# A change to a kernel

A Trainium2 kernel in raw Bass. Each change is traced through the code before it is run; then its result is given, and at the end why.

## The inputs

The reference program's inputs, by name, type and shape:

~~~text
x: float32 [4, 512, 512]
ctx_512: float32 [4, 512, 128]
mask_SxS2_bk1: bool [512, 512]
mask_BxS2_bf0: bool [4, 512]
g_xattn: float32 [1]
g_ffn: float32 [1]
L0_xattn_Wq: float32 [128, 128]
L0_xattn_bq: float32 [128]
L0_xattn_Wk: float32 [128, 128]
L0_xattn_bk: float32 [128]
L0_ffn_w_gate: float32 [2048, 512]
L0_ffn_w_up: float32 [2048, 512]
L0_ffn_w_down: float32 [512, 2048]
~~~

## The kernel

This version passes the check below. Parts that the changes do not touch are left out, as marked.

~~~python
from contextlib import ExitStack
import numpy as np
import concourse.bass as bass
from concourse import mybir
F32 = mybir.dt.float32
F16 = mybir.dt.float16
BF16 = mybir.dt.bfloat16
U8 = mybir.dt.uint8
ALU = mybir.AluOpType
ACT = mybir.ActivationFunctionType
AX = mybir.AxisListType
P = 128
B, S, D = 4, 512, 512
H = 128
I = 2048
TILES = S // P
T = B * TILES
KD = D // P
KI = I // P
NC = I // 512
CH = KD * 512
NH = 4
WARM = 8
EPS_LN = 1e-5
EPS_Q = 1e-5
QMAX = 127.0
LOW = 1536.0
ROUND = 1.5 * 2.0 ** 23
MAGIC = ROUND + float(0x6600)
MASKED = -1.5e35
NEG = -3.4028234663852886e38
SCALING = float(H) ** -0.5
GROUPS = [(0, 2), (2, 4), (4, 8), (8, 12), (12, 16)]
def group_of(t):
    return t // 2 if t < 4 else t // 4 + 1
def pair(p):
    return 2 * p, 2 * p + 2
def flamingo_block(nc, x, ctxT, attn_mask, pad_mask, gains, wqT, wkT, biases, w_gate, w_up, w_down, out):
    stack = ExitStack()
    with stack:
        def sb(name, shape, dt=F32):
            return stack.enter_context(nc.sbuf_tensor(name, shape, dt))
        def pb(name, shape, dt=F32):
            return stack.enter_context(nc.psum_tensor(name, shape, dt))
        def sem(name):
            return stack.enter_context(nc.semaphore(name))
        stage_a = sb("stage_a", [P, NC, CH])
        stage_b = sb("stage_b", [P, NC, CH])
        gate_w = sb("gate_w", [P, NC, KD, 512], BF16)
        up_w = sb("up_w", [P, NC, KD, 512], BF16)
        down_w = sb("down_w", [P, NC, KD, 512], BF16)
        abs_part = sb("abs_part", [P, 3, NC])
        wscale = sb("wscale", [P, 3])
        winv = sb("winv", [P, 3])
# ... lines 55 to 115 left out
        pD = pb("pD", [P, 512])
        pA = pb("pA", [P, 512])
        pT16 = [p[:, :].bitcast(F16).rearrange("p (k t) -> p k t", t=P) for p in pT]
        pA16 = pA[:, :].bitcast(F16).rearrange("p (k t) -> p k t", t=P)
        first_banks = [pA, pT[0], pT[1], pU[0]]
        x23 = stage_b[:, 0:2, :].rearrange("p n (j d) -> p (n j) d", d=D)
        def xt(t):
            return x01[:, t, :] if t < 2 * TILES else x23[:, t - 2 * TILES, :]
# ... lines 124 to 129 left out
        x_loaded = [sem(f"x_loaded{g}") for g in range(len(GROUPS))]
        w_loaded = [sem(f"w_loaded{n}") for n in range(3 * NC)]
        stored = sem("stored")
        consts = sem("consts")
# ... lines 134 to 139 left out
        wsum_done = sem("wsum_done")
        wsum_read = sem("wsum_read")
        wscale_done = sem("wscale_done")
        winv_done = sem("winv_done")
# ... lines 144 to 152 left out
        q_ready = sem("q_ready")
        k_ready = sem("k_ready")
        stats1_part = sem("stats1_part")
        stats1_done = sem("stats1_done")
# ... lines 157 to 159 left out
        score_done = sem("score_done")
        scored = sem("scored")
        masked = sem("masked")
        negb_ready = sem("negb_ready")
# ... lines 164 to 187 left out
        xT_done = sem("xT_done")
        xqT_ready = sem("xqT_ready")
        gate_done = sem("gate_done")
        up_done = sem("up_done")
# ... lines 192 to 205 left out
        HQ_BY = ["AP" if t < TILES else "VA" if t % TILES == 1 or t == T - 1 else "AA" for t in range(T)]
        def hq_count(who, t, h):
            return "".join(HQ_BY)[:2 * t + h + 1].count(who)
# ... lines 209 to 211 left out
        ABS_BY = ["AAAA", "AVAA", "AAAA"]
        ROUND_BY = ["PPPV", "PVPP", "PPPP"]
        SIGN_BY = ["VAVA", "VVAA", "AAAA"]
        def wait_ternary(engine, m, n):
            if SIGN_BY[m][n] == "A":
                engine.wait_ge(w_ready_act, count(SIGN_BY, "A", m, n))
            else:
                engine.wait_ge(w_ready_dve, count(SIGN_BY, "V", m, n))
        def count(table, who, m, n):
            return "".join(table)[:NC * m + n + 1].count(who)
        block = stack.enter_context(nc.Block())
        @block.sync
        def _(sp):
            def load_x(g):
                t0, t1 = GROUPS[g]
                b, j0, j1 = t0 // TILES, t0 % TILES, (t1 - 1) % TILES + 1
                if b >= 2:
                    wait_ternary(sp, 1, b - 2)
                dst = x01[:, t0:t1, :] if b < 2 else x23[:, t0 - 2 * TILES:t1 - 2 * TILES, :]
                src = x[b, j0 * P:j1 * P, :].rearrange("(j p) d -> p j d", p=P)
                sp.dma_start(dst, src).then_inc(x_loaded[g], 16)
            def load_ctx(b):
                if b >= 2:
                    sp.wait_ge(k_done, b - 1)
                sp.dma_start(ctx_s[:, b % 2, :], ctxT[b]).then_inc(ctx_loaded[b], 16)
            def load_w(m, n):
                if m == 2:
                    wait_ternary(sp, 0, n)
                sp.dma_start(stages[m][:, n, :], w_dram[m][n]).then_inc(w_loaded[NC * m + n], 16)
            def store(t):
                sp.wait_ge(final_ready, t + 1)
                b, j = divmod(t, TILES)
                sp.dma_start(out[b, j * P:(j + 1) * P, :], xt(t)).then_inc(stored, 16)
# ... lines 245 to 252 left out
            load_w(0, 3)
            for n in range(NC):
                load_w(1, n)
            load_ctx(1)
            load_x(2)
            for n in range(NC):
                load_w(2, n)
            load_ctx(2)
# ... lines 261 to 267 left out
        def _(pool):
            def pad_mask_bias(b0, b1):
                pool.tensor_scalar(pad_bias[:, b0:b1, :], pad_u8[:, b0 * S:b1 * S].rearrange("p (b t) -> p b t", t=S),
                                   MASKED, 1.0, ALU.mult, ALU.mult).then_inc(bias_made, 1)
            def attn_mask_bias(j0, j1):
                pool.tensor_scalar(attn_bias[:, j0:j1, :], attn_u8[:, j0 * S:j1 * S].rearrange("p (j t) -> p j t", t=S),
                                   MASKED, 1.0, ALU.mult, ALU.mult).then_inc(bias_made, 1)
            def mask(t):
                b, j = divmod(t, TILES)
                if t >= 2:
                    pool.wait_ge(masked, t - 1)
                pool.tensor_tensor(mask_bias[:, t % 2, :], attn_bias[:, j, :], pad_bias[:, b, :], ALU.add)\
                    .then_inc(mask_ready, 1)
            def rstd(g):
                t0, t1 = GROUPS[g]
                pool.wait_ge(stats1_done, t1)
                pool.tensor_scalar(ve1[:, t0:t1], mv1[:, t0:t1, 1], EPS_LN, 1.0, ALU.add, ALU.mult)\
                    .then_inc(ve1_done, 1)
                pool.wait_ge(ve1_done, g + 1)
                pool.tensor_tensor(rstd1[:, t0:t1], ve1[:, t0:t1], halves[:, 1:2].broadcast_to([P, t1 - t0]),
                                   ALU.pow).then_inc(rstd1_ready, 1)
            def residual1(t):
                probs_t = probs[:, t % TILES, :]
                pool.wait_ge(rgate_ready, group_of(t) + 1)
                pool.tensor_scalar(probs_t, probs_t, rgate[:, t:t + 1], 1.0, ALU.mult, ALU.mult).then_inc(gated, 1)
                pool.wait_ge(gated, t - TILES + 1)
                pool.tensor_tensor(xt(t), probs_t, xt(t), ALU.add).then_inc(x2_pool, 1)
            def std2(p):
                t0, t1 = pair(p)
                pool.wait_ge(stats2_done, t1)
                pool.tensor_scalar(ve2[:, t0:t1], mv2[:, t0:t1, 1], EPS_LN, 1.0, ALU.add, ALU.mult)\
                    .then_inc(ve2_done, 1)
                pool.wait_ge(ve2_done, p + 1)
                pool.tensor_tensor(sd2[:, t0:t1], ve2[:, t0:t1], halves[:, 0:1].broadcast_to([P, 2]),
                                   ALU.pow).then_inc(std2_ready, 1)
                pool.tensor_tensor(rs2[:, t0:t1], ve2[:, t0:t1], halves[:, 1:2].broadcast_to([P, 2]),
                                   ALU.pow).then_inc(std2_ready, 1)
            def centre(t):
                pool.wait_ge(stats2_done, t + 1)
                pool.tensor_scalar(probs[:, t % TILES, :], xt(t), mv2[:, t, 0:1], -1.0, ALU.subtract, ALU.mult)\
                    .then_inc(xm_pool, 1)
            def quantise_x(t):
                pool.wait_ge(ninv1_ready, t // 2 + 1)
                pool.wait_ge(xm_pool, t - TILES + 1)
                pool.tensor_scalar(probs[:, t % TILES, :], probs[:, t % TILES, :], ninv1[:, t:t + 1], MAGIC,
                                   ALU.mult, ALU.add).then_inc(xq_pool, 1)
            def gate_scales(p):
                t0, t1 = pair(p)
                pool.wait_ge(den1_done, p + 1)
                pool.wait_ge(std2_ready, 2 * p + 2)
                pool.tensor_tensor(xs[:, t0:t1], den1[:, t0:t1], rs2[:, t0:t1], ALU.mult).then_inc(xs_done, 1)
                if p == 0:
                    pool.wait_ge(ws127_done, 1)
                pool.wait_ge(xs_done, p + 1)
                pool.tensor_scalar(act_g[:, t0:t1], xs[:, t0:t1], ws127[:, 0:1], 1.0, ALU.mult, ALU.mult)\
                    .then_inc(act_g_ready, 1)
            def up_scales(p):
                t0, t1 = pair(p)
                if p == 0:
                    pool.wait_ge(ws127_done, 2)
                pool.tensor_scalar(act_u[:, t0:t1], xs[:, t0:t1], ws127[:, 1:2], 1.0, ALU.mult, ALU.mult)\
                    .then_inc(act_u_done, 1)
                pool.wait_ge(act_u_done, p + 1)
                pool.tensor_scalar(act_e[:, t0:t1], act_u[:, t0:t1], 1.0 / EPS_Q, 1.0, ALU.mult, ALU.mult)\
                    .then_inc(act_e_ready, 1)
            def weight_round(m, n):
                pool.wait_ge(winv_done, m + 1)
                pool.tensor_scalar(stages[m][:, n, :], stages[m][:, n, :], winv[:, m:m + 1], ROUND,
                                   ALU.mult, ALU.add).then_inc(w_round_pool, 1)
            def scale_out(t):
                if t == 0:
                    pool.wait_ge(down_k_done, 1)
                pool.wait_ge(den2_done, t + 1)
                pool.tensor_scalar(out_scale[:, t:t + 1], den2[:, t:t + 1], act_u[:, t:t + 1], down_k[:, :],
                                   ALU.mult, ALU.mult).then_inc(oscale_ready, 1)
            def quantise_hidden(t, h):
                pool.wait_ge(inv2_ready, t + 1)
                part = hid[:, t % NH, h * 1024:(h + 1) * 1024]
                pool.tensor_scalar(part, part, inv2[:, t:t + 1], MAGIC, ALU.mult, ALU.add).then_inc(hq_pool, 1)
            pool.memset(ones[:, :], 1.0).then_inc(consts, 1)
            pool.memset(round_c[:, :], ROUND).then_inc(consts, 1)
            pool.memset(nround_c[:, :], -ROUND).then_inc(consts, 1)
            pool.memset(magic_c[:, :], MAGIC).then_inc(consts, 1)
            pool.memset(halves[:, 0:1], 0.5).then_inc(consts, 1)
            pool.memset(halves[:, 1:2], -0.5).then_inc(consts, 1)
            pool.memset(ident32[:, :], 0.0).then_inc(ident_made, 1)
            pool.wait_ge(ident_made, 1)
            pool.affine_select(out=ident32[:, :], in_=ident32[:, :], compare_op=ALU.not_equal, fill=1.0,
                               base=0, pattern=[[-1, P]], channel_multiplier=1).then_inc(ident_made, 1)
            pool.wait_ge(ident_made, 2)
            pool.tensor_copy(ident[:, :], ident32[:, :]).then_inc(ident_made, 1)
            pool.wait_ge(consts, 6)
            pool.wait_ge(mask_loaded, 32)
            pad_mask_bias(0, 1)
            attn_mask_bias(0, 2)
            rstd(0)
            pool.wait_ge(bias_made, 2)
            mask(0)
            mask(1)
            attn_mask_bias(2, 4)
            pad_mask_bias(1, 4)
            pool.wait_ge(bias_made, 4)
            mask(2)
            mask(3)
            rstd(1)
            std2(0)
            weight_round(0, 0)
            weight_round(0, 1)
            gate_scales(0)
            weight_round(0, 2)
            mask(4)
            mask(5)
            std2(1)
            weight_round(1, 0)
            weight_round(1, 2)
            weight_round(1, 3)
            gate_scales(1)
            up_scales(0)
            up_scales(1)
            rstd(2)
            mask(6)
            for n in range(NC):
                weight_round(2, n)
            mask(7)
            scale_out(0)
            quantise_hidden(0, 1)
            scale_out(1)
            quantise_hidden(1, 1)
            residual1(4)
            residual1(5)
            scale_out(2)
            quantise_hidden(2, 1)
            centre(4)
            centre(5)
            std2(2)
            residual1(6)
            residual1(7)
            quantise_x(4)
            quantise_x(5)
            gate_scales(2)
            up_scales(2)
            centre(6)
            centre(7)
            std2(3)
            scale_out(3)
            quantise_hidden(3, 1)
            quantise_x(6)
            quantise_x(7)
            gate_scales(3)
            up_scales(3)
            rstd(3)
            mask(8)
            mask(9)
            for t in range(TILES, T):
                s, b = t % TILES, t // TILES
                a = TILES * (b + 1)
                p = a // 2
                more = b + 1 < B
                if s == 0 and b >= 2:
                    quantise_x(t + 2)
                    quantise_x(t + 3)
                    gate_scales(t // 2 + 1)
                    up_scales(t // 2 + 1)
                if more:
                    if s == 0:
                        mask(a + 2)
                    if s == 1:
                        mask(a + 3)
                    if s == 2:
                        residual1(a)
                        residual1(a + 1)
                        residual1(a + 2)
                        centre(a)
                        residual1(a + 3)
                        centre(a + 1)
                        std2(p)
                    if s == 3:
                        quantise_x(a)
                        quantise_x(a + 1)
                        gate_scales(p)
                        up_scales(p)
# ... lines 449 to 451 left out
                        if b + 2 < B:
                            rstd(b + 3)
                            mask(a + 4)
                            mask(a + 5)
                scale_out(t)
        @block.scalar
        def _(act):
            def weight_abs(m, n):
                act.wait_ge(w_loaded[NC * m + n], 16)
                act.activation(ternary[m][:, n, :, :].rearrange("p k n -> p (k n)"), stages[m][:, n, :], ACT.Abs,
                               accum_out=abs_part[:, m, n:n + 1]).then_inc(abs_act, 1)
            def weight_sign(m, n):
                if ROUND_BY[m][n] == "P":
                    act.wait_ge(w_round_pool, count(ROUND_BY, "P", m, n))
                else:
                    act.wait_ge(w_round_dve, count(ROUND_BY, "V", m, n))
                act.activation(ternary[m][:, n, :, :].rearrange("p k n -> p (k n)"), stages[m][:, n, :], ACT.Sign,
                               bias=nround_c[:, :]).then_inc(w_ready_act, 1)
            def q_copy(b):
                act.wait_ge(q_done, b + 1)
                if b >= 2:
                    act.wait_ge(score_done, TILES * (b - 1))
                act.activation(qT[:, b % 2, :], pA[:, :], ACT.Identity, scale=SCALING, bias=bqs[:, :])\
                    .then_inc(q_ready, 1)
            def k_copy(b):
                act.wait_ge(k_done, b + 1)
                act.activation(kT[:, b % 2, :], pA[:, :], ACT.Identity, bias=bias_s[:, 1:2]).then_inc(k_ready, 1)
            def exp(t):
                act.wait_ge(negb_ready, group_of(t) + 1)
                act.activation(probs[:, t % TILES, :], probs[:, t % TILES, :], ACT.Exp, scale=rstd1[:, t:t + 1],
                               bias=negb[:, t:t + 1], accum_out=sums[:, t:t + 1]).then_inc(exp_done, 1)
            def centre(t):
                act.wait_ge(stats2_done, t + 1)
                act.activation(probs[:, t % TILES, :], xt(t), ACT.Identity, scale=-1.0,
                               bias=mv2[:, t, 0:1]).then_inc(xm_act, 1)
            def quantise_x(t):
                act.wait_ge(ninv1_ready, t // 2 + 1)
                act.activation(probs[:, t % TILES, :], probs[:, t % TILES, :], ACT.Identity,
                               scale=ninv1[:, t:t + 1], bias=magic_c[:, :]).then_inc(xq_act, 1)
            def silu(t, n):
                c = NC * t + n
                if n == 0:
                    if t % 2 == 0:
                        act.wait_ge(act_g_ready, t // 2 + 1)
                    if t >= NH:
                        act.wait_ge(hidT_done, 2 * (t - NH) + 2)
                    if t == NH - 1:
                        act.wait_ge(bias_made, 4)
                act.wait_ge(gate_done, c + 1)
                act.activation(hid[:, t % NH, n * 512:(n + 1) * 512], pG[n % 2][:, :], ACT.Silu,
                               scale=act_g[:, t:t + 1]).then_inc(silu_done, 1)
            def quantise_hidden(t, h):
                act.wait_ge(inv2_ready, t + 1)
                part = hid[:, t % NH, h * 1024:(h + 1) * 1024]
                act.activation(part, part, ACT.Identity, scale=inv2[:, t:t + 1], bias=magic_c[:, :])\
                    .then_inc(hq_act, 1)
            def copy_hiddenT(t, h):
                act.wait_ge(hidT_done, 2 * t + h + 1)
                if t:
                    act.wait_ge(down_half, 2 * (t - 1) + h + 1)
                act.activation(hidT[:, 8 * h:8 * h + 8, :], pT16[h], ACT.Copy, bias=-LOW).then_inc(hidT_ready, 1)
            act.dma_start(wq_s[:, :], wqT).then_inc(wq_loaded, 16)
            act.dma_start(bias_s[:, :], biases).then_inc(bias_loaded, 16)
            act.dma_start(wk_s[:, :], wkT).then_inc(wk_loaded, 16)
            act.dma_start(tanh_raw[:, :], gains.broadcast_to([P, 2])).then_inc(gains_loaded, 16)
            act.wait_ge(gains_loaded, 16)
            act.activation(tanh_g[:, :], tanh_raw[:, :], ACT.Tanh).then_inc(tanh_done, 1)
            act.wait_ge(bqs_done, 1)
            q_copy(0)
            k_copy(0)
            weight_abs(0, 0)
            weight_abs(0, 1)
            exp(0)
            exp(1)
            weight_abs(0, 2)
            weight_abs(0, 3)
            centre(0)
            centre(1)
            exp(2)
            exp(3)
            act.wait_ge(consts, 6)
            weight_abs(1, 0)
            quantise_x(0)
            quantise_x(1)
            weight_sign(0, 1)
            weight_abs(1, 2)
            weight_abs(1, 3)
            silu(0, 0)
            silu(0, 1)
            weight_sign(0, 3)
            centre(2)
            centre(3)
            silu(0, 2)
            silu(0, 3)
            quantise_x(2)
            quantise_x(3)
            weight_sign(1, 2)
            silu(1, 0)
            silu(1, 1)
            weight_abs(2, 0)
            silu(1, 2)
            silu(1, 3)
            weight_abs(2, 1)
            weight_sign(1, 3)
            q_copy(1)
            weight_abs(2, 2)
            k_copy(1)
            weight_abs(2, 3)
            for n in range(NC):
                silu(2, n)
            quantise_hidden(0, 0)
            for n in range(NC):
                silu(3, n)
                weight_sign(2, n)
            copy_hiddenT(0, 0)
            copy_hiddenT(0, 1)
            quantise_hidden(1, 0)
            copy_hiddenT(1, 0)
            copy_hiddenT(1, 1)
            for t in range(TILES, 2 * TILES):
                exp(t)
            quantise_hidden(2, 0)
            q_copy(2)
            copy_hiddenT(2, 0)
            k_copy(2)
            quantise_hidden(3, 0)
            for t in range(TILES, T):
                s, b = t % TILES, t // TILES
                a = TILES * (b + 1)
                more = b + 1 < B
                silu(t, 0)
                copy_hiddenT(t - 2, 1)
                if s == 3 and b + 2 < B:
                    q_copy(b + 2)
                silu(t, 1)
                if t > TILES and HQ_BY[t - 1][0] == "A":
                    quantise_hidden(t - 1, 0)
                if s == 3 and b + 2 < B:
                    k_copy(b + 2)
                silu(t, 2)
                if t > TILES:
                    quantise_hidden(t - 1, 1)
                silu(t, 3)
                copy_hiddenT(t - 1, 0)
                if s == 1 and more:
                    for j in range(TILES):
                        exp(a + j)
            copy_hiddenT(T - 2, 1)
            quantise_hidden(T - 1, 1)
            for h in range(2):
                copy_hiddenT(T - 1, h)
        @block.tensor
        def _(pe):
            def weight_sum(m):
                pe.wait_ge(abs_act, count(ABS_BY, "A", m, NC - 1))
                if "V" in ABS_BY[m]:
                    pe.wait_ge(abs_dve, count(ABS_BY, "V", m, NC - 1))
                if m:
                    pe.wait_ge(wsum_read, m)
                pe.matmul(pD[:, 0:NC], ones[:, :], abs_part[:, m, :], start=True, stop=True)\
                  .then_inc(wsum_done, 1)
            def project_q(b):
                pe.wait_ge(ctx_loaded[b], 16)
                pe.matmul(pA[:, :], wq_s[:, :], ctx_s[:, b % 2, :], start=True, stop=True).then_inc(q_done, 1)
            def project_k(b):
                pe.wait_ge(q_ready, b + 1)
                pe.matmul(pA[:, :], wk_s[:, :], ctx_s[:, b % 2, :], start=True, stop=True).then_inc(k_done, 1)
            def score(t, bank):
                b, j = divmod(t, TILES)
                pe.matmul(bank[:, :], qT[:, b % 2, j * P:(j + 1) * P], kT[:, b % 2, :], start=True, stop=True)\
                  .then_inc(score_done, 1)
            def transpose_x(p):
                if p < 2:
                    pe.wait_ge(xq_act, 2 * p + 2)
                else:
                    pe.wait_ge(xq_pool, 2 * p + 2 - TILES)
                for i in range(2):
                    halves16 = probs[:, (2 * p + i) % TILES, :].bitcast(F16)\
                        .rearrange("p (c two) -> p c two", two=2)
                    for k in range(KD):
                        ins = pe.transpose(pA16[:, KD * i + k, :], halves16[:, k * P:(k + 1) * P, 0], ident[:, :])
                ins.then_inc(xT_done, 1)
            def gate(t, n):
                c = NC * t + n
                if n == 0 and t % 2 == 0:
                    pe.wait_ge(xqT_ready, t // 2 + 1)
                if t == 0:
                    wait_ternary(pe, 0, n)
                if c >= 2:
                    pe.wait_ge(silu_done, c - 1)
                for k in range(KD):
                    ins = pe.matmul(pG[n % 2][:, :], xqT[:, t // TILES % 2, t % TILES, k, :], gate_w[:, n, k, :],
                                    start=k == 0, stop=k == KD - 1)
                ins.then_inc(gate_done, 1)
            def up(t, n):
                c = NC * t + n
                if t == 0:
                    wait_ternary(pe, 1, n)
                if c >= 2:
                    pe.wait_ge(prod_done, c - 1)
                for k in range(KD):
                    ins = pe.matmul(pU[n % 2][:, :], xqT[:, t // TILES % 2, t % TILES, k, :], up_w[:, n, k, :],
                                    start=k == 0, stop=k == KD - 1)
                ins.then_inc(up_done, 1)
            def transpose_hidden(t, h):
                halves16 = hid[:, t % NH, :].bitcast(F16).rearrange("p (c two) -> p c two", two=2)
                if HQ_BY[t][h] == "A":
                    pe.wait_ge(hq_act, hq_count("A", t, h))
                elif HQ_BY[t][h] == "V":
                    pe.wait_ge(hq_dve, hq_count("V", t, h))
                else:
                    pe.wait_ge(hq_pool, hq_count("P", t, h))
                if t:
                    pe.wait_ge(hidT_ready, 2 * t + h - 1)
                for k in range(8):
                    c0 = (8 * h + k) * P
                    ins = pe.transpose(pT16[h][:, k, :], halves16[:, c0:c0 + P, 0], ident[:, :])
                ins.then_inc(hidT_done, 1)
            def down(t, quarter):
                if t == 0:
                    wait_ternary(pe, 2, quarter)
                elif quarter == 0:
                    pe.wait_ge(final_ready, t)
                if quarter % 2 == 0:
                    pe.wait_ge(hidT_ready, 2 * t + quarter // 2 + 1)
                for k in range(4 * quarter, 4 * quarter + 4):
                    ins = pe.matmul(pD[:, :], hidT[:, k, :], down_w[:, k // KD, k % KD, :],
                                    start=k == 0, stop=k == KI - 1)
                if quarter % 2 == 1:
                    ins.then_inc(down_half, 1)
            pe.wait_ge(consts, 1)
            for _ in range(WARM):
                pe.matmul(pU[1][:, 0:P], ones[:, :], ones[:, :], start=True, stop=True)
            pe.wait_ge(wq_loaded, 16)
            project_q(0)
            pe.wait_ge(wk_loaded, 16)
            project_k(0)
            pe.wait_ge(k_ready, 1)
            for t in range(TILES):
                score(t, first_banks[t])
            pe.wait_ge(consts, 6)
            pe.wait_ge(ident_made, 3)
            pe.wait_ge(scored, 1)
            weight_sum(0)
            transpose_x(0)
            gate(0, 0)
            gate(0, 1)
            weight_sum(1)
            gate(0, 2)
            gate(0, 3)
            pe.wait_ge(xqT_ready, 1)
            transpose_x(1)
            for n in range(NC):
                gate(1, n)
                up(0, n)
            pe.wait_ge(xqT_ready, 2)
            project_q(1)
            gate(2, 0)
            up(1, 0)
            project_k(1)
            gate(2, 1)
            up(1, 1)
            weight_sum(2)
            pe.wait_ge(k_ready, 2)
            score(4, pA)
            gate(2, 2)
            up(1, 2)
            gate(2, 3)
            up(1, 3)
            pe.wait_ge(scored, 5)
            score(5, pA)
            gate(3, 0)
            up(2, 0)
            transpose_hidden(0, 0)
            gate(3, 1)
            up(2, 1)
            pe.wait_ge(scored, 6)
            score(6, pA)
            transpose_hidden(0, 1)
            gate(3, 2)
            up(2, 2)
            gate(3, 3)
            up(2, 3)
            pe.wait_ge(scored, 7)
            score(7, pA)
            up(3, 0)
            up(3, 1)
            transpose_hidden(1, 0)
            pe.wait_ge(wsum_read, 3)
            down(0, 0)
            down(0, 1)
            up(3, 2)
            down(0, 2)
            transpose_hidden(1, 1)
            down(0, 3)
            up(3, 3)
            pe.wait_ge(scored, 2 * TILES)
            project_q(2)
            down(1, 0)
            down(1, 1)
            project_k(2)
            transpose_hidden(2, 0)
            down(1, 2)
            down(1, 3)
            pe.wait_ge(k_ready, 3)
            transpose_x(2)
            transpose_hidden(2, 1)
            pe.wait_ge(xqT_ready, 3)
            transpose_x(3)
            for t in range(TILES, T):
                s, b = t % TILES, t // TILES
                a = TILES * (b + 1)
                p = a // 2
                more = b + 1 < B
                if s == 2 and more:
                    gate(t, 0)
                    up(t, 0)
                    down(t - 2, 0)
                    down(t - 2, 1)
                    gate(t, 1)
                    up(t, 1)
                    down(t - 2, 2)
                    down(t - 2, 3)
                    gate(t, 2)
                    up(t, 2)
                    transpose_hidden(t - 1, 0)
                    gate(t, 3)
                    up(t, 3)
                    transpose_hidden(t - 1, 1)
                    continue
                gate(t, 0)
                up(t, 0)
                if s == 0 and more:
                    pe.wait_ge(k_ready, b + 2)
                    pe.wait_ge(xqT_ready, 2 * b + (1 if b >= 2 else 2))
                    score(a, pA)
                if s == 1 and more:
                    pe.wait_ge(scored, a + 2)
                    score(a + 2, pA)
                if s == 3 and b + 2 < B:
                    pe.wait_ge(scored, a + TILES)
                    project_q(b + 2)
                down(t - 2, 0)
                gate(t, 1)
                up(t, 1)
                if s == 0 and b >= 2:
                    if more:
                        pe.wait_ge(scored, a + 1)
                    transpose_x(t // 2 + 1)
                if s == 3 and b + 2 < B:
                    project_k(b + 2)
                down(t - 2, 1)
                gate(t, 2)
                up(t, 2)
                if s == 0 and more:
                    pe.wait_ge(scored, a + 1)
                    pe.wait_ge(xqT_ready, 2 * b + 2)
                    score(a + 1, pA)
                if s == 1 and more:
                    pe.wait_ge(scored, a + 3)
                    score(a + 3, pA)
                transpose_hidden(t - 1, 0)
                down(t - 2, 2)
                gate(t, 3)
                up(t, 3)
                transpose_hidden(t - 1, 1)
                if s == 3 and more:
                    if b + 2 < B:
                        pe.wait_ge(k_ready, b + 3)
                    else:
                        pe.wait_ge(scored, a + TILES)
                    transpose_x(p)
                down(t - 2, 3)
            for q in range(4):
                down(T - 2, q)
            for h in range(2):
                transpose_hidden(T - 1, h)
            for q in range(4):
                down(T - 1, q)
        @block.vector
        def _(dve):
            def stats1(t0, t1):
                dve.wait_ge(x_loaded[group_of(t0)], 16)
                for t in range(t0, t1):
                    dve.bn_stats(st1[:, t, :], xt(t)).then_inc(stats1_part, 1)
                for t in range(t0, t1):
                    dve.wait_ge(stats1_part, t + 1)
                    dve.bn_aggr(mv1[:, t, :], st1[:, t, :]).then_inc(stats1_done, 1)
            def score(t, bank):
                dve.wait_ge(score_done, t + 1)
                dve.wait_ge(stats1_done, t + 1)
                if t >= TILES:
                    dve.wait_ge(xT_done, (t - TILES) // 2 + 1)
                dve.scalar_tensor_tensor(probs[:, t % TILES, :], xt(t), mv1[:, t, 0:1], bank[:, :],
                                         ALU.subtract, ALU.mult).then_inc(scored, 1)
                dve.wait_ge(scored, t + 1)
                dve.wait_ge(mask_ready, t + 1)
                dve.tensor_tensor_reduce(probs[:, t % TILES, :], probs[:, t % TILES, :], mask_bias[:, t % 2, :],
                                         1.0, NEG, ALU.add, ALU.max, mx[:, t:t + 1]).then_inc(masked, 1)
            def exp_bias(g):
                t0, t1 = GROUPS[g]
                dve.wait_ge(masked, t1)
                dve.wait_ge(rstd1_ready, g + 1)
                dve.scalar_tensor_tensor(negb[:, t0:t1], mx[:, t0:t1], -1.0, rstd1[:, t0:t1], ALU.mult, ALU.mult)\
                   .then_inc(negb_ready, 1)
            def gate_sums(g):
                t0, t1 = GROUPS[g]
                dve.wait_ge(exp_done, t1)
                dve.scalar_tensor_tensor(ssum[:, t0:t1], mx[:, t0:t1], MASKED / 2, sums[:, t0:t1],
                                         ALU.is_gt, ALU.mult).then_inc(ssum_done, 1)
                dve.wait_ge(ssum_done, g + 1)
                dve.reciprocal(rsum[:, t0:t1], ssum[:, t0:t1]).then_inc(rsum_done, 1)
                dve.wait_ge(rsum_done, g + 1)
                dve.tensor_scalar(rgate[:, t0:t1], rsum[:, t0:t1], tanh_g[:, 0:1], None, ALU.mult)\
                   .then_inc(rgate_ready, 1)
            def residual1(t):
                dve.wait_ge(rgate_ready, group_of(t) + 1)
                dve.scalar_tensor_tensor(xt(t), probs[:, t % TILES, :], rgate[:, t:t + 1], xt(t),
                                         ALU.mult, ALU.add).then_inc(x2_dve, 1)
            def stats2(t):
                if t < TILES:
                    dve.wait_ge(x2_dve, t + 1)
                else:
                    dve.wait_ge(x2_pool, t - TILES + 1)
                dve.bn_stats(st2[:, t, :], xt(t)).then_inc(stats2_part, 1)
                dve.wait_ge(stats2_part, t + 1)
                dve.bn_aggr(mv2[:, t, :], st2[:, t, :]).then_inc(stats2_done, 1)
            def absmax_x(t):
                if t < TILES:
                    dve.wait_ge(xm_act, t + 1)
                else:
                    dve.wait_ge(xm_pool, t - TILES + 1)
                dve.tensor_reduce(am1[:, t:t + 1], probs[:, t % TILES, :], AX.X, ALU.max, apply_absolute_value=True)\
                   .then_inc(am1_done, 1)
            def inverse_x(p):
                t0, t1 = pair(p)
                dve.wait_ge(am1_done, t1)
                dve.wait_ge(std2_ready, 2 * p + 1)
                dve.scalar_tensor_tensor(den1[:, t0:t1], sd2[:, t0:t1], QMAX * EPS_Q, am1[:, t0:t1],
                                         ALU.mult, ALU.add).then_inc(den1_done, 1)
                dve.wait_ge(den1_done, p + 1)
                dve.reciprocal(rec1[:, t0:t1], den1[:, t0:t1]).then_inc(rec1_done, 1)
                dve.wait_ge(rec1_done, p + 1)
                dve.tensor_scalar(ninv1[:, t0:t1], rec1[:, t0:t1], -QMAX, None, ALU.mult).then_inc(ninv1_ready, 1)
            def reciprocal_scale(p):
                t0, t1 = pair(p)
                dve.wait_ge(act_e_ready, p + 1)
                dve.reciprocal(rec_e[:, t0:t1], act_e[:, t0:t1]).then_inc(rec_e_done, 1)
            def copy_xT(p):
                b = p // 2
                dve.wait_ge(xT_done, p + 1)
                if b >= 2:
                    dve.wait_ge(up_done, NC * (TILES * (b - 2) + 2 * (p % 2) + 2))
                dve.tensor_scalar(xqT[:, b % 2, 2 * (p % 2):2 * (p % 2) + 2, :, :].rearrange("p j k t -> p (j k) t"),
                                  pA16, -LOW, None, ALU.add).then_inc(xqT_ready, 1)
            def product(t, n):
                c = NC * t + n
                dve.wait_ge(up_done, c + 1)
                dve.wait_ge(silu_done, c + 1)
                part = hid[:, t % NH, n * 512:(n + 1) * 512]
                dve.tensor_tensor(part, pU[n % 2][:, :], part, ALU.mult).then_inc(prod_done, 1)
            def absmax_hidden(t, h):
                dve.wait_ge(prod_done, NC * t + 2 * h + 2)
                dve.tensor_reduce(am2[:, t, h:h + 1], hid[:, t % NH, h * 1024:(h + 1) * 1024], AX.X, ALU.max,
                                  apply_absolute_value=True).then_inc(am2_part, 1)
            def inverse_hidden(t):
                dve.wait_ge(am2_part, 2 * t + 2)
                dve.tensor_tensor(am2m[:, t:t + 1], am2[:, t, 0:1], am2[:, t, 1:2], ALU.max).then_inc(am2_done, 1)
                dve.wait_ge(am2_done, t + 1)
                dve.wait_ge(rec_e_done, t // 2 + 1)
                dve.scalar_tensor_tensor(den2[:, t:t + 1], am2m[:, t:t + 1], 1.0 / QMAX, rec_e[:, t:t + 1],
                                         ALU.mult, ALU.add).then_inc(den2_done, 1)
                dve.wait_ge(den2_done, t + 1)
                dve.reciprocal(inv2[:, t:t + 1], den2[:, t:t + 1]).then_inc(inv2_ready, 1)
            def quantise_hidden(t, h):
                dve.wait_ge(inv2_ready, t + 1)
                part = hid[:, t % NH, h * 1024:(h + 1) * 1024]
                dve.tensor_scalar(part, part, inv2[:, t:t + 1], MAGIC, ALU.mult, ALU.add).then_inc(hq_dve, 1)
            def residual2(t):
                dve.wait_ge(down_half, 2 * t + 2)
                dve.wait_ge(oscale_ready, t + 1)
                dve.scalar_tensor_tensor(xt(t), pD[:, :], out_scale[:, t:t + 1], xt(t), ALU.mult, ALU.add)\
                   .then_inc(final_ready, 1)
            def weight_abs(m, n):
                dve.wait_ge(w_loaded[NC * m + n], 16)
                dve.tensor_reduce(abs_part[:, m, n:n + 1], stages[m][:, n, :], AX.X, ALU.add,
                                  apply_absolute_value=True).then_inc(abs_dve, 1)
            def weight_scale(m):
                dve.wait_ge(wsum_done, m + 1)
                dve.tensor_reduce(wsum[:, m:m + 1], pD[:, 0:NC], AX.X, ALU.add).then_inc(wsum_read, 1)
                dve.wait_ge(wsum_read, m + 1)
                dve.tensor_scalar(wscale[:, m:m + 1], wsum[:, m:m + 1], 1.0 / (D * I), EPS_Q, ALU.mult, ALU.add)\
                   .then_inc(wscale_done, 1)
                dve.wait_ge(wscale_done, m + 1)
                dve.reciprocal(winv[:, m:m + 1], wscale[:, m:m + 1]).then_inc(winv_done, 1)
                if m < 2:
                    dve.tensor_scalar(ws127[:, m:m + 1], wscale[:, m:m + 1], 1.0 / QMAX, None, ALU.mult)\
                       .then_inc(ws127_done, 1)
                else:
                    dve.tensor_scalar(down_k[:, :], wscale[:, 2:3], tanh_g[:, 1:2], None, ALU.mult)\
                       .then_inc(down_k_done, 1)
            def weight_round(m, n):
                dve.wait_ge(winv_done, m + 1)
                dve.tensor_scalar(stages[m][:, n, :], stages[m][:, n, :], winv[:, m:m + 1], ROUND,
                                  ALU.mult, ALU.add).then_inc(w_round_dve, 1)
            def weight_ternary(m, n):
                chunk = ternary[m][:, n, :, :].rearrange("p k n -> p (k n)")
                if ROUND_BY[m][n] == "P":
                    dve.wait_ge(w_round_pool, count(ROUND_BY, "P", m, n))
                else:
                    dve.wait_ge(w_round_dve, count(ROUND_BY, "V", m, n))
                dve.tensor_scalar(chunk, stages[m][:, n, :], ROUND, 1.0, ALU.subtract, ALU.min).then_inc(w_upper, 1)
                dve.wait_ge(w_upper, count(SIGN_BY, "V", m, n))
                dve.tensor_scalar(chunk, chunk, -1.0, None, ALU.max).then_inc(w_ready_dve, 1)
            dve.wait_ge(bias_loaded, 16)
            dve.tensor_scalar(bqs[:, :], bias_s[:, 0:1], SCALING, None, ALU.mult).then_inc(bqs_done, 1)
            stats1(0, 2)
            score(0, first_banks[0])
            score(1, first_banks[1])
            exp_bias(0)
            stats1(2, 4)
            score(2, first_banks[2])
            dve.wait_ge(tanh_done, 1)
            gate_sums(0)
            residual1(0)
            residual1(1)
            stats2(0)
            stats2(1)
            score(3, first_banks[3])
            exp_bias(1)
            absmax_x(0)
            absmax_x(1)
            inverse_x(0)
            weight_scale(0)
            weight_round(0, 3)
            weight_ternary(0, 0)
            gate_sums(1)
            copy_xT(0)
            residual1(2)
            residual1(3)
            stats2(2)
            stats2(3)
            weight_abs(1, 1)
            weight_ternary(0, 2)
            weight_scale(1)
            absmax_x(2)
            absmax_x(3)
            inverse_x(1)
            weight_round(1, 1)
            weight_ternary(1, 0)
            weight_ternary(1, 1)
            copy_xT(1)
            stats1(4, 8)
            reciprocal_scale(0)
            reciprocal_scale(1)
            product(0, 0)
            product(0, 1)
            absmax_hidden(0, 0)
            product(0, 2)
            product(0, 3)
            absmax_hidden(0, 1)
            inverse_hidden(0)
            product(1, 0)
            product(1, 1)
            weight_scale(2)
            absmax_hidden(1, 0)
            score(4, pA)
            product(1, 2)
            product(1, 3)
            absmax_hidden(1, 1)
            inverse_hidden(1)
            score(5, pA)
            product(2, 0)
            product(2, 1)
            absmax_hidden(2, 0)
            score(6, pA)
            product(2, 2)
            product(2, 3)
            absmax_hidden(2, 1)
            inverse_hidden(2)
            score(7, pA)
            exp_bias(2)
            product(3, 0)
            product(3, 1)
            absmax_hidden(3, 0)
            product(3, 2)
            gate_sums(2)
            residual2(0)
            product(3, 3)
            absmax_hidden(3, 1)
            inverse_hidden(3)
            stats2(4)
            stats2(5)
            residual2(1)
            absmax_x(4)
            absmax_x(5)
            inverse_x(2)
            stats2(6)
            stats2(7)
            copy_xT(2)
            reciprocal_scale(2)
            absmax_x(6)
            absmax_x(7)
            inverse_x(3)
            copy_xT(3)
            reciprocal_scale(3)
            stats1(8, 12)
            for t in range(TILES, T):
                s, b = t % TILES, t // TILES
                a = TILES * (b + 1)
                p = a // 2
                g = b + 2
                more = b + 1 < B
                if t > TILES:
                    residual2(t - 3)
                product(t, 0)
                if t > TILES and HQ_BY[t - 1][0] == "V":
                    quantise_hidden(t - 1, 0)
                if more:
                    if s == 0:
                        score(a, pA)
                    if s == 1:
                        score(a + 2, pA)
                    if s == 3:
                        absmax_x(a)
                        absmax_x(a + 1)
                        inverse_x(p)
                if s == 2 and more:
                    gate_sums(g)
                product(t, 1)
                absmax_hidden(t, 0)
                if s == 0 and b >= 2:
                    copy_xT(t // 2 + 1)
                    reciprocal_scale(t // 2 + 1)
                product(t, 2)
                if more:
                    if s == 0:
                        score(a + 1, pA)
                    if s == 1:
                        score(a + 3, pA)
                        exp_bias(g)
                    if s == 2:
                        stats2(a)
                        stats2(a + 1)
                    if s == 3:
                        stats2(a + 2)
                        stats2(a + 3)
                product(t, 3)
                absmax_hidden(t, 1)
                inverse_hidden(t)
                if s == 3 and more:
                    copy_xT(p)
                    reciprocal_scale(p)
                    absmax_x(a + 2)
                    absmax_x(a + 3)
                    inverse_x(p + 1)
                    if b + 2 < B:
                        stats1(a + TILES, a + 2 * TILES)
            quantise_hidden(T - 1, 0)
            for t in range(T - 3, T):
                residual2(t)
_TRANSPOSED = ("ctx_512", "L0_xattn_Wq", "L0_xattn_Wk", "L0_ffn_w_gate", "L0_ffn_w_up", "L0_ffn_w_down")
def _laid_out(inputs):
    a = {name: np.asarray(v) for name, v in inputs.items()}
    for name in _TRANSPOSED:
        a[name] = np.swapaxes(a[name], -1, -2)
    for name in ("L0_ffn_w_gate", "L0_ffn_w_up"):
        a[name] = a[name].reshape(KD, P, NC, 512).transpose(2, 1, 0, 3).reshape(NC, P, CH)
    a["L0_ffn_w_down"] = a["L0_ffn_w_down"].reshape(NC, KD, P, 512).transpose(0, 2, 1, 3).reshape(NC, P, CH)
    a["mask_SxS2_bk1"] = a["mask_SxS2_bk1"].reshape(TILES, P, S).transpose(1, 0, 2).reshape(P, TILES * S)
    a["mask_BxS2_bf0"] = a["mask_BxS2_bf0"].reshape(1, B * S)
    a["gains"] = np.stack([a["g_xattn"].reshape(1), a["g_ffn"].reshape(1)], axis=1)
    a["biases"] = np.stack([a["L0_xattn_bq"], a["L0_xattn_bk"]], axis=1)
    return a
_INS = ["x", "ctx_512", "mask_SxS2_bk1", "mask_BxS2_bf0", "gains", "L0_xattn_Wq", "L0_xattn_Wk", "biases",
        "L0_ffn_w_gate", "L0_ffn_w_up", "L0_ffn_w_down"]
def kernel(**inputs):
# ... lines 1129 to 1133 left out
    for name in _INS:
        a = np.ascontiguousarray(laid[name])
        arrays[f"in_{name}"] = a
        args.append(nc.dram_tensor(f"in_{name}", a.shape, mybir.dt.from_np(a.dtype), kind="ExternalInput").ap())
    out = nc.dram_tensor("out", (B, S, D), F32, kind="ExternalOutput").ap()
# ... lines 1139 to 1142 left out
~~~

## The check

Each version is built for the chip and then run in the instruction-level simulator with its race detector on. The run must end, and the outputs must be finite and agree with the reference within bounds. A version can fail by a data race, a semaphore race, a deadlock, NaN or inf, wrong values, a read of memory that it has not written, or a refusal by the build. The simulator fills memory that was never written with NaN and refuses most reads of bytes that still belong to an earlier tile.

## Change 1, to the kernel above

~~~diff
--- before.py
+++ after.py
@@ -386,9 +386,9 @@
             up_scales(1)
             rstd(2)
             mask(6)
+            mask(7)
             for n in range(NC):
                 weight_round(2, n)
-            mask(7)
             scale_out(0)
             quantise_hidden(0, 1)
             scale_out(1)
@@ -538,11 +538,13 @@
             weight_abs(1, 3)
             silu(0, 0)
             silu(0, 1)
+            q_copy(1)
             weight_sign(0, 3)
             centre(2)
             centre(3)
             silu(0, 2)
             silu(0, 3)
+            k_copy(1)
             quantise_x(2)
             quantise_x(3)
             weight_sign(1, 2)
@@ -551,26 +553,31 @@
             weight_abs(2, 0)
             silu(1, 2)
             silu(1, 3)
+            weight_sign(1, 3)
             weight_abs(2, 1)
-            weight_sign(1, 3)
-            q_copy(1)
             weight_abs(2, 2)
-            k_copy(1)
             weight_abs(2, 3)
-            for n in range(NC):
-                silu(2, n)
+            silu(2, 0)
+            silu(2, 1)
             quantise_hidden(0, 0)
-            for n in range(NC):
-                silu(3, n)
-                weight_sign(2, n)
+            silu(2, 2)
+            silu(2, 3)
+            silu(3, 0)
             copy_hiddenT(0, 0)
+            weight_sign(2, 0)
+            silu(3, 1)
+            weight_sign(2, 1)
+            silu(3, 2)
             copy_hiddenT(0, 1)
+            weight_sign(2, 2)
+            silu(3, 3)
             quantise_hidden(1, 0)
-            copy_hiddenT(1, 0)
-            copy_hiddenT(1, 1)
+            weight_sign(2, 3)
             for t in range(TILES, 2 * TILES):
                 exp(t)
+            copy_hiddenT(1, 0)
             quantise_hidden(2, 0)
+            copy_hiddenT(1, 1)
             q_copy(2)
             copy_hiddenT(2, 0)
             k_copy(2)
@@ -697,65 +704,70 @@
             gate(0, 0)
             gate(0, 1)
             weight_sum(1)
+            pe.wait_ge(xqT_ready, 1)
+            project_q(1)
             gate(0, 2)
             gate(0, 3)
-            pe.wait_ge(xqT_ready, 1)
+            project_k(1)
+            gate(1, 0)
+            up(0, 0)
+            gate(1, 1)
+            up(0, 1)
+            pe.wait_ge(k_ready, 2)
             transpose_x(1)
-            for n in range(NC):
-                gate(1, n)
-                up(0, n)
+            gate(1, 2)
+            up(0, 2)
             pe.wait_ge(xqT_ready, 2)
-            project_q(1)
+            score(4, pA)
+            gate(1, 3)
+            up(0, 3)
+            pe.wait_ge(scored, 5)
+            score(5, pA)
             gate(2, 0)
             up(1, 0)
-            project_k(1)
+            weight_sum(2)
             gate(2, 1)
             up(1, 1)
-            weight_sum(2)
-            pe.wait_ge(k_ready, 2)
-            score(4, pA)
+            pe.wait_ge(scored, 6)
+            score(6, pA)
             gate(2, 2)
             up(1, 2)
+            transpose_hidden(0, 0)
             gate(2, 3)
             up(1, 3)
-            pe.wait_ge(scored, 5)
-            score(5, pA)
+            pe.wait_ge(scored, 7)
+            score(7, pA)
             gate(3, 0)
             up(2, 0)
-            transpose_hidden(0, 0)
+            transpose_hidden(0, 1)
             gate(3, 1)
             up(2, 1)
-            pe.wait_ge(scored, 6)
-            score(6, pA)
-            transpose_hidden(0, 1)
             gate(3, 2)
             up(2, 2)
+            transpose_hidden(1, 0)
             gate(3, 3)
             up(2, 3)
-            pe.wait_ge(scored, 7)
-            score(7, pA)
+            pe.wait_ge(wsum_read, 3)
             up(3, 0)
+            down(0, 0)
             up(3, 1)
-            transpose_hidden(1, 0)
-            pe.wait_ge(wsum_read, 3)
-            down(0, 0)
             down(0, 1)
+            transpose_hidden(1, 1)
             up(3, 2)
             down(0, 2)
-            transpose_hidden(1, 1)
+            up(3, 3)
             down(0, 3)
-            up(3, 3)
             pe.wait_ge(scored, 2 * TILES)
             project_q(2)
+            transpose_hidden(2, 0)
             down(1, 0)
             down(1, 1)
             project_k(2)
-            transpose_hidden(2, 0)
             down(1, 2)
+            transpose_hidden(2, 1)
             down(1, 3)
             pe.wait_ge(k_ready, 3)
             transpose_x(2)
-            transpose_hidden(2, 1)
             pe.wait_ge(xqT_ready, 3)
             transpose_x(3)
             for t in range(TILES, T):
@@ -1003,51 +1015,51 @@
             copy_xT(1)
             stats1(4, 8)
             reciprocal_scale(0)
-            reciprocal_scale(1)
             product(0, 0)
             product(0, 1)
             absmax_hidden(0, 0)
             product(0, 2)
+            score(4, pA)
             product(0, 3)
             absmax_hidden(0, 1)
             inverse_hidden(0)
+            score(5, pA)
             product(1, 0)
+            weight_scale(2)
+            reciprocal_scale(1)
             product(1, 1)
-            weight_scale(2)
+            score(6, pA)
             absmax_hidden(1, 0)
-            score(4, pA)
             product(1, 2)
             product(1, 3)
             absmax_hidden(1, 1)
             inverse_hidden(1)
-            score(5, pA)
+            score(7, pA)
+            exp_bias(2)
             product(2, 0)
             product(2, 1)
             absmax_hidden(2, 0)
-            score(6, pA)
             product(2, 2)
             product(2, 3)
             absmax_hidden(2, 1)
             inverse_hidden(2)
-            score(7, pA)
-            exp_bias(2)
+            gate_sums(2)
             product(3, 0)
             product(3, 1)
             absmax_hidden(3, 0)
             product(3, 2)
-            gate_sums(2)
-            residual2(0)
+            stats2(4)
             product(3, 3)
             absmax_hidden(3, 1)
             inverse_hidden(3)
-            stats2(4)
+            residual2(0)
             stats2(5)
-            residual2(1)
             absmax_x(4)
             absmax_x(5)
             inverse_x(2)
             stats2(6)
             stats2(7)
+            residual2(1)
             copy_xT(2)
             reciprocal_scale(2)
             absmax_x(6)
~~~

### Trace

1. Hunks in order.
- Pool: `mask(7)` moves ahead of the four `weight_round(2, n)` (mask_bias slot 1, `masked`, `mask_ready`).
- Scalar: `q_copy(1)` and `k_copy(1)` move up among `silu(0, *)` (pA, qT/kT slot 1). `weight_sign(1, 3)` moves ahead of `weight_abs(2, 1)`. The `silu(2, *)`, `silu(3, *)`, `weight_sign(2, *)`, `quantise_hidden` and `copy_hiddenT` calls are re-interleaved (hid, hidT, `hq_act`, `hidT_ready`).
- Tensor: `project_q(1)`, `project_k(1)` and scores 4 to 7 move earlier on pA; `weight_sum(2)`, the hidden transposes and the `down` quarters are reordered.
- Vector: `score(4..7)`, `weight_scale(2)`, `reciprocal_scale(1)`, `gate_sums(2)`, `stats2(4)` and `residual2(0..1)` move.
No buffer, shape or operand is new, so space and operand legality do not change.

2. Pool `mask(7)`: does it block `weight_round(2, 0)` in a cycle? It waits `masked >= 6`, which is Vector `score(5)`. Vector `score(5)` now precedes `weight_scale(2)`, so `weight_round(2, 0)`, which waits `winv_done >= 3`, already comes later. Slot 1 was last read by `score(5)`, covered by `masked >= 6`. `mask(6)` waits `masked >= 5`, from `score(4)`. No cycle here.

3. pA across the early projections. `transpose_x(0)` fills pA and Vector `copy_xT(0)` reads it. Tensor has `pe.wait_ge(xqT_ready, 1)` directly before `project_q(1)`, so the read is over. `q_copy(1)` waits `q_done >= 2`; `project_k(1)` waits `q_ready >= 2`; `k_copy(1)` waits `k_done >= 2`; `pe.wait_ge(k_ready, 2)` comes before `transpose_x(1)`; `pe.wait_ge(xqT_ready, 2)` comes before `score(4, pA)`; then `scored` 5, 6 and 7 guard scores 5 to 7. Each reuse of the bank has its wait, which meets the Trainium skill's PSUM rule that engines be kept apart per bank and quadrant by semaphores.

4. Liveness of the first stretch. Scalar `q_copy(1)` sits before `weight_sign(0, 3)`, and `gate(0, 3)` needs that sign. Tensor issues `project_q(1)` before `gate(0, 2)` and `gate(0, 3)`, so `q_copy(1)` can finish. `k_copy(1)` follows `silu(0, 3)`, which needs `gate(0, 3)`, issued before `project_k(1)`. `gate(1, 0)` has c=4 and needs `silu_done >= 3`, from `silu(0, 2)`, which precedes `k_copy(1)`. `transpose_x(1)` needs `xq_act >= 4` from `quantise_x(3)`, after `k_copy(1)`. These are all reachable.

5. Next stretch. `up(0, 0)` needs Vector `weight_ternary(1, 0)`, which follows `inverse_x(1)` and so needs `xm_act` 4 from `centre(3)`; that comes before `silu(0, 2)`. `up(0, 2)` needs `weight_sign(1, 2)` and `prod_done >= 1`; Vector gets past `copy_xT(1)` because `transpose_x(1)` is issued earlier. Vector `score(4)` follows `product(0, 2)`; Tensor issues `up(0, 2)` and then `score(4, pA)`. `up(0, 3)` needs `weight_sign(1, 3)`, now after `silu(1, 3)`, which needs `gate(1, 3)`, issued directly before `up(0, 3)`. This holds.

6. Does score overwrite live probs? `score(4)` and `score(5)` wait `xT_done >= 1`; `score(6)` and `score(7)` wait `xT_done >= 2`. Slots 0 to 3 were last read by `transpose_x(0)` and `transpose_x(1)`. Closed by `dve.wait_ge(xT_done, (t - TILES) // 2 + 1)`.

7. `weight_sum(2)` needs `abs_act` 11. Scalar reaches `weight_abs(2, 3)` after `weight_sign(1, 3)`, with no gate later than `gate(1, 3)`. Vector then has `weight_scale(2)` after `product(1, 0)`, and Tensor issues `up(1, 0)` then `weight_sum(2)`. Pool's `weight_round(2, *)` proceeds afterwards.

8. Tile 0's first hidden transpose: `transpose_hidden(0, 0)` follows `up(1, 2)`. It waits `hq_act >= 1` from `quantise_hidden(0, 0)`, which sits after `silu(2, 1)`. That needs `gate_done >= 10`, which is `gate(2, 1)`, issued earlier. Its `inv2_ready >= 1` comes from `inverse_hidden(0)`, ahead of Vector `score(5)`. Satisfied.

9. `transpose_hidden(0, 1)`: `HQ_BY[0]` is "AP", so `hq_pool >= 1`, from Pool `quantise_hidden(0, 1)` after `weight_round(2, *)` and `scale_out(0)`. Reachable by step 7.

10. `transpose_hidden(1, 0)`: which instruction frees it, and can that one run? Tensor order is now
`gate(3, 2)`, `up(2, 2)`, `transpose_hidden(1, 0)`, `gate(3, 3)`, `up(2, 3)`.
`HQ_BY[1]` is "AP" because 1 < TILES, so the branch is `pe.wait_ge(hq_act, hq_count("A", t, h))`. The string prefix has length 2*1+0+1 = 3, "APA", so the count is 2. `hq_act` is incremented only by Scalar `quantise_hidden`: first (0, 0), second (1, 0).
Scalar order is now `silu(3, 2)`, `copy_hiddenT(0, 1)`, `weight_sign(2, 2)`, `silu(3, 3)`, `quantise_hidden(1, 0)`.
`silu(3, 3)` has c = 4*3+3 = 15 and runs `act.wait_ge(gate_done, c + 1)`, so `gate_done >= 16`. Increment 16 is the last matmul of `gate(3, 3)`; the 15 earlier gates are (0, 0) through (3, 2). `gate(3, 3)` stands behind `transpose_hidden(1, 0)` in Tensor's stream.
Tensor therefore holds at `hq_act >= 2` with value 1, and Scalar holds at `gate_done >= 16` with value 15. Each needs the other's later instruction.

11. Could something break that cycle? The Trainium skill says Scalar's queue is strict FIFO, and that Tensor's only reordering is pulling a weight load ahead, with matmuls in program order. A blocked wait on Tensor keeps `gate(3, 3)` back, and no other engine increments `hq_act` or `gate_done`. In the old order, `transpose_hidden(1, 0)` came after `gate(3, 3)` and `score(7, pA)`, so the same Scalar placement was harmless there. The cycle stands on every schedule.

12. Remaining places, briefly. The old wait before `down(0, 0)`, `pe.wait_ge(wsum_read, 3)`, is kept. Vector `residual2(0)` after `inverse_hidden(3)` still gates `down(1, 0)` through `final_ready`. `copy_hiddenT` order (0, 0), (0, 1), (1, 0), (1, 1) is unchanged, as are the sign and abs orders, so the counted waits keep their meaning. None of the later code is reached.

13. Weighing: pA ordering and the count orders hold up to the stall, so no race is expected before it. The circular wait between `transpose_hidden(1, 0)` on Tensor and `silu(3, 3)` ahead of `quantise_hidden(1, 0)` on Scalar depends on program order alone. The forecast is a deadlock.

Verdict before the run: it deadlocks (chance of passing: 2 in 100).

### Result

The version deadlocked.

~~~text
DeadlockException: Deadlock detected!
simulate(): machine quiescent with 29 timeline(s) still parked — deadlock:
  core 0 I-1090: parked on SemWait { wait: SyncWait { sync_type: semaphore, id: 193, ant_name: Some("hq_act"), wait_mode: sem_ge_imm, wait_value: Some(2), wait_reg: None }, receive_overhead_ns: 12 }
  core 0 I-223: parked on SemWait { wait: SyncWait { sync_type: semaphore, id: 161, ant_name: Some("rgate_ready"), wait_mode: sem_ge_imm, wait_value: Some(3), wait_reg: None }, receive_overhead_ns: 35 }
  core 0 I-2562: parked on SemWait { wait: SyncWait { sync_type: semaphore, id: 185, ant_name: Some("up_done"), wait_mode: sem_ge_imm, wait_value: Some(12), wait_reg: None }, receive_overhead_ns: 11 }
[cut]
~~~

## Trying a fix

Step 10 found this fault. The message's I-1090 parked on `hq_act` >= 2 is Tensor's `transpose_hidden(1, 0)`; `up_done` >= 12 is Vector's `product(2, 3)`, and `rgate_ready` >= 3 is Pool's `residual1(4)`, both downstream. The rest is cut.

~~~diff
--- before.py
+++ after.py
@@ -571,6 +571,6 @@
             copy_hiddenT(0, 1)
             weight_sign(2, 2)
+            quantise_hidden(1, 0)
             silu(3, 3)
-            quantise_hidden(1, 0)
             weight_sign(2, 3)
             for t in range(TILES, 2 * TILES):
~~~

`quantise_hidden(1, 0)` now needs only `inv2_ready` 2, from products fed by `up(1, 3)`, so it frees the transpose ahead of `gate(3, 3)`. The order of `hq_act` increments stays, and so do the `silu_done` counts. Downstream, `gate_sums(2)` needs the four exps, which follow `weight_sign(2, 3)`; Pool supplies its rounding. `down`, `residual2` and `transpose_x(2)` trace through. The remaining risk is a hidden race or an alias in left-out lines. Chance of passing: 90 in 100.

The patched version passed the check.

The run confirms that the version, with `quantise_hidden(1, 0)` ahead of `silu(3, 3)`, ends without deadlock, race or wrong values in the simulator; the patched version was not run on a chip. The patch cures the fault. It keeps the early `transpose_hidden(1, 0)` and gives up one freedom on Scalar: `silu(3, 3)` now stands behind the wait for `inv2_ready` 2. Moving `transpose_hidden(1, 0)` behind `gate(3, 3)` on Tensor would break the same cycle (not run).

## Why change 1 failed

The rule comes from the code's program order and the Trainium skill: Scalar's queue is strict FIFO, and Tensor pulls only weight loads ahead. A wait can therefore end only if neither its producer nor anything ahead of the producer needs, directly or through another queue, an instruction queued behind that wait. Before the change, Scalar's quantise also followed `silu(3, 3)`, but `gate(3, 3)` stood ahead of the transpose on Tensor and protected that order. A chip would hang too (not run).

The trace in hindsight. Steps 10 and 11 decided it, and both hold. Recounted: 4 + 4 + 4 + 3 = 15 gates precede `gate(3, 3)`, so `silu(3, 3)` needs 16. The message confirms the Tensor side directly; the Scalar side follows from the code. Reaching these waits supports steps 4, 5, 7, 8 and 9 on liveness up to the stall. The pass of the patched version agrees with the pA waits of step 3 and the orders of step 12 in the simulator, and settles nothing beyond it. The verdict did not rest on left-out lines.

To carry over. When waits or their producers are reordered on in-order queues, evaluate each counted wait to its exact producing call, then check that neither that call nor anything ahead of it needs, directly or through another queue, an instruction queued behind the wait.
